# A change to a kernel

A Trainium2 kernel in raw Bass. Each change is traced through the code before it is run; then its result is given, and at the end why.

## The inputs

The reference program's inputs, by name, type and shape:

~~~text
x: float32 [2, 96, 96, 96]
L0_conv_in_proj_w: float32 [384, 96]
L0_conv_off1_w: float32 [192, 192, 3, 3]
L0_conv_off1_b: float32 [192]
L0_conv_bn_gamma: float32 [192]
L0_conv_bn_beta: float32 [192]
L0_conv_bn_mean: float32 [192]
L0_conv_bn_var: float32 [192]
L0_conv_off2_w: float32 [2, 192, 1, 1]
L0_conv_x_proj_weight: float32 [4, 38, 192]
L0_conv_dt_projs_weight: float32 [4, 192, 6]
L0_conv_dt_projs_bias: float32 [4, 192]
L0_conv_A_logs: float32 [768, 16]
L0_conv_Ds: float32 [768]
L0_conv_ln_gamma: float32 [192]
L0_conv_ln_beta: float32 [192]
L0_conv_out_proj_w: float32 [96, 192]
L1_conv_norm_g: float32 [96]
L1_conv_norm_b: float32 [96]
L1_conv_gate_w1: float32 [24, 96]
L1_conv_gate_b1: float32 [24]
L1_conv_gate_w2: float32 [4, 24]
L1_conv_gate_b2: float32 [4]
L1_conv_in_proj_w: float32 [384, 96]
L1_conv_conv_w: float32 [192, 1, 4]
L1_conv_conv_b: float32 [192]
L1_conv_x_proj_w: float32 [38, 192]
L1_conv_dt_proj_w: float32 [192, 6]
L1_conv_dt_proj_b: float32 [192]
L1_conv_A_log: float32 [192, 16]
L1_conv_D: float32 [192]
L1_conv_out_proj_w: float32 [96, 192]
L2_conv_in_proj_w: float32 [384, 96]
L2_conv_conv_w: float32 [192, 1, 3, 3]
L2_conv_conv_b: float32 [192]
L2_conv_x_proj_w: float32 [4, 38, 192]
L2_conv_dt_w: float32 [4, 192, 6]
L2_conv_dt_b: float32 [4, 192]
L2_conv_A_logs: float32 [768, 16]
L2_conv_Ds: float32 [768]
L2_conv_gn_gamma: float32 [192]
L2_conv_gn_beta: float32 [192]
L2_conv_out_proj_w: float32 [96, 192]
L3_conv_in_proj_w: float32 [96, 384]
L3_conv_conv_w: float32 [192, 1, 3, 3]
L3_conv_conv_b: float32 [192]
L3_conv_x_proj_weight: float32 [4, 192, 38]
L3_conv_dt_proj_weight: float32 [4, 192, 6]
L3_conv_dt_proj_bias: float32 [4, 192]
L3_conv_A_log: float32 [192, 16]
L3_conv_D_skip: float32 [192]
L3_conv_ln_gamma: float32 [192]
L3_conv_ln_beta: float32 [192]
L3_conv_out_proj_w: float32 [192, 96]
~~~

## The kernel

This version passes the check below. Parts that the changes do not touch are left out, as marked.

~~~python
from contextlib import ExitStack
import numpy as np
import concourse.bass as bass
from concourse import mybir
F32 = mybir.dt.float32
BF16 = mybir.dt.bfloat16
U16 = mybir.dt.uint16
ALU = mybir.AluOpType
ACT = mybir.ActivationFunctionType
P = 128
IMAGES = 2
CH = 96
HID = 192
TILES = 3
STATES = 16
RANK = 6
DIRS = 4
SIDE = 96
PADDED = SIDE + 2
L = SIDE * SIDE
# ... lines 21 to 25 left out
TAPS = 9
SEQ_TAPS = 4
BC_ROWS = 2 * IMAGES * STATES
DBL_ROWS = BC_ROWS + IMAGES * RANK
PARTS = 3
ONE = 1
RESET_DELTA = 1.0e30
class Phase:
# ... lines 34 to 44 left out
    def ps(self, name, shape, dt=F32):
        return self.stack.enter_context(self.nc.psum_tensor(f"{self.name}_{name}", shape, dt))
# ... lines 47 to 63 left out
CHUNK = MAJORS * SIDE
CHUNKS = L // CHUNK
# ... lines 66 to 97 left out
def norm_gate(nc, x_d, w, out_d, gate_d):
    with Phase(nc, "ng") as ph:
        x, scale, bias = group_norm_head(nc, ph, x_d, w)
        N = SUB
# ... lines 102 to 130 left out
        p_c = ph.ps("p_c", [CH, IMAGES, 512])
        p_v = ph.ps("p_v", [IMAGES, 512])
        p_r = ph.ps("p_r", [CH, IMAGES, 512])
        p_hid = ph.ps("p_hid", [HIDS, 512])
        p_log = ph.ps("p_log", [P, BLOCKS_T * IMAGES, DIRS])
        p_gt = ph.ps("p_gt", [IMAGES * DIRS, 512])
# ... lines 137 to 161 left out
        with ph.block() as block:
# ... lines 163 to 183 left out
            def _(t_):
# ... lines 185 to 195 left out
                def spread(s):
# ... lines 197 to 215 left out
                def transpose(s):
                    t_.wait_ge(soft, (s + 1) * SOFT + ONE)
                    t_.wait_ge(gt_ready, s + ONE)
                    for m in range(BLOCKS_T):
                        last = nc.tensor.transpose(p_gt[:, m * P:(m + 1) * P],
                                                   lg[:, s % DEEP, m * IMAGES:(m + 1) * IMAGES, :].rearrange("p b k -> p (b k)"), eye[:])
                    last.then_inc(transposed, 1)
# ... lines 223 to 226 left out
                for t in range(TURNS):
# ... lines 228 to 231 left out
                    if step(t - 2):
                        spread(t - 2)
# ... lines 234 to 391 left out
def project(nc, l, x_d, w, xs_d, z_d, normed):
    with Phase(nc, f"proj{l}") as ph:
        N = SUB
# ... lines 395 to 399 left out
        HALF = P // 2
# ... lines 401 to 409 left out
        bank = [ph.ps(f"bank{b}", [P, 512]) for b in range(BANKS)]
# ... lines 411 to 420 left out
        def bank_of(s, half, m):
            return bank[(s * 2 * TILES + half * TILES + m) % BANKS]
        with ph.block() as block:
# ... lines 424 to 467 left out
            def _(t):
                def free(s, half, m):
                    n = s * 2 * TILES + half * TILES + m - BANKS
# ... lines 471 to 477 left out
                for s in range(STEPS):
# ... lines 479 to 485 left out
                    for half, done in ((0, xs_psum), (1, z_psum)):
                        for m in range(TILES):
                            free(s, half, m)
                        for b in range(IMAGES):
                            nc.tensor.matmul(bank_of(s, half, b)[:, 0:N], win[:, half, 0, :], src[b], start=True, stop=True).then_inc(done, 1)
                        for b in range(IMAGES):
                            rows = slice(b * HALF, (b + 1) * HALF)
                            last = nc.tensor.matmul(bank_of(s, half, 2)[rows, 0:N], win[:, half, 1 + b, rows], src[b], start=True, stop=True)
# ... lines 494 to 503 left out
def conv_depthwise(nc, l, w, xs_d, u_d):
    with Phase(nc, f"conv{l}") as ph:
        N = SUB
# ... lines 507 to 518 left out
        psum = [ph.ps(f"psum{j}", [P, TILES, 512]) for j in range(2)]
# ... lines 520 to 529 left out
        with ph.block() as block:
# ... lines 531 to 548 left out
            def _(t):
                t.wait_ge(loaded, 16 * 3 + ONE)
                t.wait_ge(edges, 2 + ONE)
                for s in range(STEPS):
                    t.wait_ge(rows_loaded[band(s)], 16 + ONE)
                    t.wait_ge(summed, max(s - 1, 0) * SUMS + ONE)
                    for m in range(TILES):
                        for n, tap in enumerate(PE_TAPS):
# ... lines 557 to 562 left out
            def _(d):
                d.wait_ge(loaded, 16 * 3 + ONE)
                d.wait_ge(edges, 2 + ONE)
                for s in range(STEPS):
                    d.wait_ge(rows_loaded[band(s)], 16 + ONE)
                    d.wait_ge(u_ready, max(s - 1, 0) * TILES + ONE)
                    for n, tap in enumerate(DVE_TAPS):
# ... lines 570 to 591 left out
def conv_sampled(nc, w, xs_d, u_d):
    with Phase(nc, "conv0") as ph:
        N = SUB
# ... lines 595 to 599 left out
        HALF = P // 2
# ... lines 601 to 617 left out
        p_conv = ph.ps("p_conv", [P, TILES, 512])
        p_off = ph.ps("p_off", [OFFS, 512])
        p_frac = [ph.ps(f"p_frac{j}", [P, 2, 512]) for j in range(2)]
# ... lines 621 to 629 left out
        spread = ph.sem("spread")
# ... lines 631 to 634 left out
        with ph.block() as block:
# ... lines 636 to 649 left out
            def _(g):
                g.memset(grid[:, :, 0, :], 0.0).then_inc(edges, 1)
                g.memset(grid[:, :, PADDED - 1, :], 0.0).then_inc(edges, 1)
                for s in range(STEPS):
                    g.wait_ge(tanh_done, s + 1 + ONE)
                    g.wait_ge(spread, max(s - 1, 0) * TILES + ONE)
                    g.tensor_scalar(frac[:, s % 2, :], tanh[:], 0.5, 0.5, ALU.mult, ALU.add).then_inc(frac_ready, 1)
            @block.tensor
            def _(t):
# ... lines 659 to 661 left out
                def convolve_low(s):
                    t.wait_ge(rows_loaded[band(s)], 16 + ONE)
                    t.wait_ge(gelu_done, max(s * TILES - 1, 0) + ONE)
                    for tap in range(TAPS):
                        first, end = tap == 0, tap == TAPS - 1
                        for m in range(2):
                            nc.tensor.matmul(p_conv[:, m, 0:N], taps[:, tap, 0, :], rows_of(s, m, tap), start=first, stop=False)
                        for m in range(2):
                            half = slice(m * HALF, (m + 1) * HALF)
                            last = nc.tensor.matmul(p_conv[:, m, 0:N], taps[half, tap, 1 + m, :], rows_of(s, 2, tap)[half],
                                                    start=False, stop=end)
                            if end:
                                last.then_inc(conv_done, 1)
                def convolve_high(s):
                    t.wait_ge(gelu_done, s * TILES + ONE)
                    for tap in range(TAPS):
                        for m in range(2):
                            half = slice(m * HALF, (m + 1) * HALF)
                            nc.tensor.matmul(p_conv[half, 2, 0:N], taps[:, tap, 3 + m, half], rows_of(s, m, tap),
# ... lines 681 to 690 left out
                def spread_offsets(s, m):
# ... lines 692 to 698 left out
                    last.then_inc(spread, 1)
# ... lines 700 to 735 left out
            def _(d):
# ... lines 737 to 743 left out
                nc.vector.tensor_tensor(tmp[:], shift[:], scale[:], ALU.mult).then_inc(consts, 1)
                d.wait_ge(consts, 6 + ONE)
                nc.vector.tensor_tensor(shift[:], tmp[:], bn[:, 2, :], ALU.add).then_inc(consts, 1)
                d.wait_ge(edges, 2 + ONE)
                for s in range(STEPS):
                    d.wait_ge(rows_loaded[band(s)], 16 + ONE)
                    for m in range(TILES):
                        v = s * TILES + m
                        r0 = s * ROWS + 1
                        fy = p_frac[v % 2][:, 0, 0:N].rearrange("p (r c) -> p r c", c=SIDE)
                        fx = p_frac[v % 2][:, 1, 0:N].rearrange("p (r c) -> p r c", c=SIDE)
                        here = grid[:, m, r0:r0 + ROWS, 1:1 + SIDE]
                        below = grid[:, m, r0 + 1:r0 + 1 + ROWS, 1:1 + SIDE]
                        d.wait_ge(lerp, v * STEP + ONE)
                        nc.vector.tensor_tensor(diff[:], grid[:, m, r0:r0 + ROWS + 1, 2:2 + SIDE],
                                                grid[:, m, r0:r0 + ROWS + 1, 1:1 + SIDE], ALU.subtract).then_inc(lerp, 1)
                        d.wait_ge(spread, v + 1 + ONE)
                        d.wait_ge(lerp, v * STEP + 1 + ONE)
                        nc.vector.tensor_tensor(top[:], diff[:, 0:ROWS, :], fx, ALU.mult).then_inc(lerp, 1)
                        nc.vector.tensor_tensor(bot[:], diff[:, 1:ROWS + 1, :], fx, ALU.mult).then_inc(lerp, 1)
                        d.wait_ge(lerp, v * STEP + 2 + ONE)
                        nc.vector.tensor_tensor(top[:], top[:], here, ALU.add).then_inc(lerp, 1)
                        d.wait_ge(lerp, v * STEP + 3 + ONE)
                        nc.vector.tensor_tensor(bot[:], bot[:], below, ALU.add).then_inc(lerp, 1)
                        d.wait_ge(lerp, v * STEP + 5 + ONE)
                        nc.vector.tensor_tensor(bot[:], bot[:], top[:], ALU.subtract).then_inc(lerp, 1)
                        d.wait_ge(lerp, v * STEP + 6 + ONE)
                        nc.vector.tensor_tensor(bot[:], bot[:], fy, ALU.mult).then_inc(lerp, 1)
                        d.wait_ge(lerp, v * STEP + 7 + ONE)
                        d.wait_ge(u_stored[s % 2], 16 * (s // 2) + ONE)
                        nc.vector.tensor_tensor(u_o[:, s % 2, m, :].rearrange("p (r c) -> p r c", c=SIDE), bot[:], top[:],
                                                ALU.add).then_inc(lerp, 1)
DT_ROWS = (BC_ROWS, 96)
EXP_AND_LN = "natural_log_exp_and_others"
def prepare(nc, l, w, map_d, delta_d, du_d, bc_d):
    with Phase(nc, f"prep{l}") as ph:
        DW = CHUNK
        N = SUB
        PIECES = DW // N
        SLOTS = 3
# ... lines 784 to 790 stand in the diff
        wdt = ph.sb("wdt", [P, DIRS, TILES, P])
        ones = ph.sb("ones", [P, 1])
        dtv = ph.sb("dtv", [P, DTV_SLOTS, N])
# ... lines 794 to 800 stand in the diff
        dbl_done = ph.sem("dbl_done")
        dtv_ready = ph.sem("dtv_ready")
        bc_stored = [ph.sem(f"bc_stored{b}") for b in range(DTV_SLOTS)]
        dt_done = ph.sem("dt_done")
        abs_done = ph.sem("abs_done")
        exp_done = ph.sem("exp_done")
        log_done = ph.sem("log_done")
        delta_ready = ph.sem("delta_ready")
        du_ready = ph.sem("du_ready")
        reset_done = ph.sem("reset_done")
        delta_stored = [ph.sem(f"delta_stored{b}") for b in range(SLOTS)]
        du_stored = [ph.sem(f"du_stored{b}") for b in range(SLOTS)]
        walks = WALKS[l]
        TURN = 2 * CHUNKS if walks[0][0] == "col" else 0
        COPIES = TILES * (2 if walks[0][0] == "window" or walks[0][2] == "snake" else 1)
        grids = [grid[:, m, :].rearrange("p (r c) -> p r c", c=SIDE) for m in range(TILES)]
        def chunk(c):
            return (c + TURN) % ALL
        def place(v):
            c, n = divmod(v, PIECES)
            at = chunk(c) * DW + n * N
            return slice(at, at + N)
        def piece(v):
            c, n = divmod(v, PIECES)
            return useq[:, c % SLOTS, :, n * N:(n + 1) * N]
        with ph.block() as block:
            @block.sync
            def _(sp):
                def load_band(c):
                    sp.dma_start(grid[:, :, c * DW:(c + 1) * DW], map_d[:, :, c * DW:(c + 1) * DW]).then_inc(grid_loaded[c], 16)
                load_band(0)
                sp.dma_start(wx[:], w["wx"]).then_inc(loaded, 16)
                sp.dma_start(ones[:], w["dt_ones"]).then_inc(loaded, 16)
                for q in DT_ROWS:
                    sp.dma_start(wdt[q:q + K], w["wdt"]).then_inc(loaded, 16)
                for c in range(1, 3):
                    load_band(c)
                def store_bc(v):
                    sp.wait_ge(dtv_ready, v + 1 + ONE)
                    sp.dma_start(bc_d[:, place(v)], dtv[0:BC_ROWS, v % DTV_SLOTS, :]).then_inc(bc_stored[v % DTV_SLOTS], 16)
                def store_du(v):
                    sp.wait_ge(du_ready, v + 1 + ONE)
                    sp.dma_start(du_d[:, :, place(v)], piece(v)).then_inc(du_stored[v // PIECES % SLOTS], 16)
                def store_delta(v):
# ... lines 845 to 847 left out
                        sp.wait_ge(delta_ready, v + 1 + ONE)
                    sp.dma_start(delta_d[:, :, place(v)], delta[:, v % SLOTS]).then_inc(delta_stored[v % SLOTS], 16)
                for v in range(2):
                    store_bc(v)
                for v in range(STEPS):
                    if v + 2 < STEPS:
                        store_bc(v + 2)
                    if l != 0:
                        store_delta(v)
                    store_du(v)
                    if l == 0:
                        store_delta(v)
                    if v % 2 == 1 and v // 2 + 3 < CHUNKS:
                        load_band(v // 2 + 3)
                for b in range(DTV_SLOTS):
                    sp.wait_ge(bc_stored[b], 16 * STEPS // DTV_SLOTS + ONE)
                for b in range(SLOTS):
                    sp.wait_ge(delta_stored[b], 16 * STEPS // SLOTS + ONE)
                    sp.wait_ge(du_stored[b], 16 * PIECES * ((ALL - 1 - b) // SLOTS + 1) + ONE)
            @block.gpsimd
            def _(g):
                for c in range(ALL):
                    k, own = divmod(chunk(c), CHUNKS)
                    if c < CHUNKS:
                        g.wait_ge(grid_loaded[c], 16 + ONE)
                    g.wait_ge(du_stored[c % SLOTS], 16 * PIECES * (c // SLOTS) + ONE)
                    for m in range(TILES):
                        for src, dst in walk_pairs(walks[k], own, grids[m], useq[:, c % SLOTS, m, :]):
                            g.tensor_copy(dst, src).then_inc(useq_ready, 1)
            @block.tensor
            def _(t):
                def project(v):
                    if v % PIECES == 0:
                        t.wait_ge(useq_ready, (v // PIECES + 1) * COPIES + ONE)
                    t.wait_ge(dtv_ready, max(v - 1, 0) + ONE)
                    for m in range(TILES):
                        last = nc.tensor.matmul(p_dbl[v % 2][:, 0:N], wx[:, chunk(v // PIECES) // CHUNKS, m, :], piece(v)[:, m, :],
                                                start=(m == 0), stop=(m == 2))
                    last.then_inc(dbl_done, 1)
# ... lines 887 to 897 stand in the diff
                for v in range(STEPS):
                    expand(v)
                    if v + 2 < STEPS:
                        project(v + 2)
            @block.scalar
# ... lines 903 to 915 stand in the diff
                    a.wait_ge(exp_done, v + 1 + ONE)
                    nc.scalar.activation(sp_b[:, v % 2], sp_b[:, v % 2], ACT.Ln, bias=1.0).then_inc(log_done, 1)
                nc.scalar.preload_act_table_set(EXP_AND_LN)
                a.wait_ge(loaded, 16 * 4 + ONE)
                for v in range(2):
                    take(v)
                for v in range(STEPS):
                    magnitude(v)
                    if v + 2 < STEPS:
                        take(v + 2)
                    log_of_sum(v)
            @block.vector
            def _(d):
                def softplus(v):
# ... lines 930 to 936 stand in the diff
                    nc.vector.tensor_tensor(piece(v), delta[:, v % SLOTS], piece(v), ALU.mult).then_inc(du_ready, 1)
                def reset(v):
                    first = -(v % PIECES) * N % WINDOW
                    d.wait_ge(du_ready, v + 1 + ONE)
                    nc.vector.memset(delta[:, v % SLOTS, :, first::WINDOW], RESET_DELTA).then_inc(reset_done, 1)
                for v in range(STEPS):
                    softplus(v)
                    times_u(v)
                    if l == 0:
                        reset(v)
def prepare_causal(nc, l, w, map_d, map_cols, delta_d, du_d, bc_d, useq_d):
    with Phase(nc, f"prep{l}") as ph:
        N = SUB
        PAIR = 2
        MAJ = 8
        DW = MAJ * SIDE
        HALO = SEQ_TAPS - 1
        PER = SIDE // MAJ
        PAIRS = DIRS * PER
        STEPS = PAIRS * PAIR
        SLOTS = 4
# ... lines 958 to 964 stand in the diff
        useq = ph.sb("useq", [P, SLOTS, TILES, DW])
        tapv = ph.sb("tapv", [P, TILES, SEQ_TAPS])
        conv_b = ph.sb("conv_b", [P, TILES])
        wx = ph.sb("wx", [P, TILES, P])
        wdt = ph.sb("wdt", [P, TILES, P])
        ones = ph.sb("ones", [P, 1])
        dtv = ph.sb("dtv", [P, DTV_SLOTS, N])
        sp_b = ph.sb("softplus", [P, PAIR, TILES, N])
        delta = ph.sb("delta", [P, DELTA_SLOTS, TILES, N])
        p_dbl = [ph.ps(f"p_dbl{b}", [P, 512]) for b in range(PAIR)]
        p_dt = [ph.ps(f"p_dt{b}", [P, TILES, 512]) for b in range(PAIR)]
        loaded = ph.sem("loaded")
        grid_loaded = [ph.sem(f"grid_loaded{j}") for j in range(PER)]
        halo_ready = ph.sem("halo_ready")
        raw_ready = ph.sem("raw_ready")
        first_ready = ph.sem("first_ready")
        tapped = [ph.sem(f"tapped{m}") for m in range(TILES)]
        useq_ready = ph.sem("useq_ready")
        useq_stored = [ph.sem(f"useq_stored{b}") for b in range(SLOTS)]
        dbl_done = ph.sem("dbl_done")
        dtv_ready = ph.sem("dtv_ready")
        bc_stored = [ph.sem(f"bc_stored{b}") for b in range(DTV_SLOTS)]
        dt_done = ph.sem("dt_done")
        abs_done = ph.sem("abs_done")
        exp_done = ph.sem("exp_done")
        log_done = ph.sem("log_done")
        delta_ready = ph.sem("delta_ready")
        du_ready = ph.sem("du_ready")
        delta_stored = [ph.sem(f"delta_stored{b}") for b in range(DELTA_SLOTS)]
        du_stored = [ph.sem(f"du_stored{b}") for b in range(SLOTS)]
        walks = WALKS[l]
        grids = [grid[:, m, :].rearrange("p (r c) -> p r c", c=map_cols)[:, :, (map_cols - SIDE) // 2:(map_cols - SIDE) // 2 + SIDE]
                 for m in range(TILES)]
        def pair(j):
            return 0 <= j < PAIRS
        def piece(v):
            j, b = divmod(v, PAIR)
            return useq[:, j % SLOTS, :, b * N:(b + 1) * N]
        def walk(j, m):
# ... lines 1004 to 1012 left out
        with ph.block() as block:
            @block.sync
            def _(sp):
                def store_u(j):
                    sp.wait_ge(useq_ready, j + 1 + ONE)
                    sp.dma_start(useq_d[:, :, j * DW:(j + 1) * DW], useq[:, j % SLOTS]).then_inc(useq_stored[j % SLOTS], 16)
                def store_bc(v):
                    sp.wait_ge(dtv_ready, v + 1 + ONE)
                    sp.dma_start(bc_d[:, v * N:(v + 1) * N], dtv[0:BC_ROWS, v % DTV_SLOTS, :]).then_inc(bc_stored[v % DTV_SLOTS], 16)
                def store_delta(v):
                    sp.wait_ge(delta_ready, v + 1 + ONE)
                    sp.dma_start(delta_d[:, :, v * N:(v + 1) * N], delta[:, v % DELTA_SLOTS]).then_inc(delta_stored[v % DELTA_SLOTS], 16)
                def store_du(v):
                    sp.wait_ge(du_ready, v + 1 + ONE)
                    sp.dma_start(du_d[:, :, v * N:(v + 1) * N], piece(v)).then_inc(du_stored[v // PAIR % SLOTS], 16)
                def load_band(j):
                    band = slice(j * MAJ * map_cols, (j + 1) * MAJ * map_cols)
                    sp.dma_start(grid[:, :, band], map_d[:, :, band]).then_inc(grid_loaded[j], 16)
                for j in range(AHEAD):
                    load_band(j)
                    if j == 0:
# ... lines 1034 to 1037 left out
                        for q in DT_ROWS:
                            sp.dma_start(wdt[q:q + K], w["wdt"][:, 0]).then_inc(loaded, 16)
# ... lines 1040 to 1052 left out
                for b in range(DTV_SLOTS):
                    sp.wait_ge(bc_stored[b], 16 * STEPS // DTV_SLOTS + ONE)
                for b in range(DELTA_SLOTS):
                    sp.wait_ge(delta_stored[b], 16 * STEPS // DELTA_SLOTS + ONE)
                for b in range(SLOTS):
                    sp.wait_ge(useq_stored[b], 16 * PAIRS // SLOTS + ONE)
                    sp.wait_ge(du_stored[b], 16 * STEPS // SLOTS + ONE)
            @block.gpsimd
            def _(g):
                def times_u(v):
                    g.wait_ge(delta_ready, v + 1 + ONE)
                    g.wait_ge(useq_stored[v // PAIR % SLOTS], 16 * (v // PAIR // SLOTS + 1) + ONE)
                    g.wait_ge(dbl_done, v + 1 + ONE)
                    g.tensor_tensor(piece(v), delta[:, v % DELTA_SLOTS], piece(v), ALU.mult).then_inc(du_ready, 1)
# ... lines 1067 to 1086 left out
            def _(t):
# ... lines 1088 to 1093 left out
                def expand(v):
                    t.wait_ge(dtv_ready, v + 1 + ONE)
                    t.wait_ge(delta_ready, max(v - 1, 0) + ONE)
                    for m in range(TILES):
                        q = DT_ROWS[m % 2]
                        last = nc.tensor.matmul(p_dt[v % 2][:, m, 0:N], wdt[q:q + K, m, :], dtv[q:q + K, v % DTV_SLOTS, :],
                                                start=True, stop=True)
                    last.then_inc(dt_done, 1)
# ... lines 1102 to 1110 left out
            def _(a):
                def first_tap(j, m):
                    a.wait_ge(raw_ready, j * TILES + m + 1 + ONE)
                    a.wait_ge(du_stored[j % SLOTS], 16 * PAIR * (j // SLOTS) + ONE)
                    nc.scalar.activation(useq[:, j % SLOTS, m, :], raw[:, m, HALO:HALO + DW], ACT.Identity, bias=conv_b[:, m:m + 1],
                                         scale=tapv[:, m, SEQ_TAPS - 1:SEQ_TAPS]).then_inc(first_ready, 1)
                def silu(j):
                    for m in range(TILES):
                        a.wait_ge(tapped[m], (j + 1) * MULTS + ONE)
                    nc.scalar.activation(useq[:, j % SLOTS], useq[:, j % SLOTS], ACT.Silu).then_inc(useq_ready, 1)
                def take(v):
                    a.wait_ge(dbl_done, v + 1 + ONE)
                    a.wait_ge(dt_done, max(v - DTV_SLOTS + 1, 0) + ONE)
                    a.wait_ge(bc_stored[v % DTV_SLOTS], 16 * (v // DTV_SLOTS) + ONE)
                    nc.scalar.activation(dtv[:, v % DTV_SLOTS, :], p_dbl[v % 2][:, 0:N], ACT.Identity, bias=ones[:]).then_inc(dtv_ready, 1)
                a.wait_ge(loaded, 16 * 6 + ONE)
                for i in range(-AHEAD, PAIRS):
                    if pair(i + 1):
                        nc.scalar.preload_act_table_set(EXP_AND_LN)
                        for v in range((i + 1) * PAIR, (i + 2) * PAIR):
                            a.wait_ge(dt_done, v + 1 + ONE)
                            a.wait_ge(delta_ready, max(v - 1, 0) + ONE)
                            nc.scalar.activation(sp_b[:, v % PAIR], p_dt[v % 2][:, :, 0:N], ACT.Abs).then_inc(abs_done, 1)
                        for v in range((i + 1) * PAIR, (i + 2) * PAIR):
                            a.wait_ge(abs_done, v + 1 + ONE)
                            nc.scalar.activation(sp_b[:, v % PAIR], sp_b[:, v % PAIR], ACT.Exp, scale=-1.0).then_inc(exp_done, 1)
                        for v in range((i + 1) * PAIR, (i + 2) * PAIR):
                            a.wait_ge(exp_done, v + 1 + ONE)
                            nc.scalar.activation(sp_b[:, v % PAIR], sp_b[:, v % PAIR], ACT.Ln, bias=1.0).then_inc(log_done, 1)
# ... lines 1140 to 1150 left out
            def _(d):
                def add_taps(j, m):
                    own = useq[:, j % SLOTS, m, :]
# ... lines 1154 to 1158 left out
                def softplus(v):
# ... lines 1160 to 1162 left out
                    nc.vector.scalar_tensor_tensor(out=delta[:, v % DELTA_SLOTS], in0=p_dt[v % 2][:, :, 0:N], scalar=0.0, in1=sp_b[:, v % PAIR],
# ... lines 1164 to 1175 left out
UNROLL = 4
CHUNK_SLOTS = 2
CPU = P // STATES
GROUPS = P // CPU
QUAD = 32
PER_QUAD = QUAD // CPU
BLOCKS = P // QUAD
UNITS = TILES * GROUPS
# ... lines 1184 to 1194 left out
PAIR = 2
# ... lines 1196 to 1215 left out
def scan(nc, l, w, delta_d, du_d, bc_d, y_d):
    with Phase(nc, f"scan{l}") as ph:
        T = STEP_T
        H = T // 2
        QUARTER = H // 2
# ... lines 1221 to 1224 left out
        rsel = ph.sb("rsel", [P, PER_QUAD, QUAD])
# ... lines 1226 to 1234 left out
        da = [ph.ps(f"da{b}", [P, T]) for b in range(DELTA_BANKS)]
        p_du = ph.ps("p_du", [P, T])
        p_y = [ph.ps(f"p_y{b}", [P, H]) for b in range(2)]
# ... lines 1238 to 1266 left out
        with ph.block() as block:
            @block.sync
            def _(sp):
                def load_first():
                    sources = [(n, src, half) for n, src in enumerate((delta_d, du_d)) for half in range(2)]
                    for j in range(2):
                        for n, src, half in sources:
                            rows = slice((2 * n + half) * QUAD, (2 * n + half + 1) * QUAD)
                            sp.dma_start(dd[rows, 0, 0:1, j, :], src[j * QUAD:(j + 1) * QUAD, 0:1, half * H:(half + 1) * H]).then_inc(first_loaded, 16)
                    for r in (0, IMAGES):
                        sp.dma_start(bc[:, 0, r, :], bc_d[r * STATES:(r + 1) * STATES, 0:T].unsqueeze(1).broadcast_to([STATES, CPU, T])).then_inc(first_loaded, 16)
                    for j in (2, 3, 0, 1):
                        tiles = slice(0, TILES) if j >= 2 else slice(1, TILES)
                        for n, src, half in sources:
                            rows = slice((2 * n + half) * QUAD, (2 * n + half + 1) * QUAD)
                            sp.dma_start(dd[rows, 0, tiles, j, :], src[j * QUAD:(j + 1) * QUAD, tiles, half * H:(half + 1) * H]).then_inc(loaded[0], 16)
                    for r in (1, IMAGES + 1):
                        sp.dma_start(bc[:, 0, r, :], bc_d[r * STATES:(r + 1) * STATES, 0:T].unsqueeze(1).broadcast_to([STATES, CPU, T])).then_inc(loaded[0], 16)
                def load(at, s):
                    for n, src in enumerate((delta_d, du_d)):
                        for half in range(2):
                            rows = slice((2 * n + half) * QUAD, (2 * n + half + 1) * QUAD)
                            for j in range(BLOCKS):
                                sp.dma_start(dd[rows, s, :, j, :], src[j * QUAD:(j + 1) * QUAD, :, bass.ds(at + half * H, H)]).then_inc(loaded[s], 16)
                    for r in range(2 * IMAGES):
                        sp.dma_start(bc[:, s, r, :], bc_d[r * STATES:(r + 1) * STATES, bass.ds(at, T)].unsqueeze(1).broadcast_to([STATES, CPU, T])).then_inc(loaded[s], 16)
                def store(c, at):
                    sp.wait_ge(y_ready, c * EIGHTS + EIGHTS + ONE)
                    for half in range(2):
                        for b in range(2):
                            sp.dma_start(y_d[b * 64:(b + 1) * 64, :, bass.ds(at + half * H, H)],
                                         y[half * 64:(half + 1) * 64, b::2, :]).then_inc(y_stored, 16)
# ... lines 1299 to 1339 left out
            def _(a):
                def constants_of(chunk, s):
                    a.wait_ge(da_ready, nth(chunk * UNITS, -UNITS) + ONE)
                    a.wait_ge(kept, nth(chunk * UNITS, -UNITS) + ONE)
                    nc.scalar.activation(a_cur[:, s, :], a_all[:, bass.ds(chunk, 1), :].rearrange("p k u -> p (k u)"), ACT.Copy,
# ... lines 1345 to 1360 left out
                def rounds(r, first, last):
                    q = r * ROUND
                    for u in range(ROUND):
# ... lines 1364 to 1374 left out
                        if u % UNITS == UNITS // 2 and not (last and u > ROUND - UNITS):
                            chunk = r * UNROLL + (u // UNITS + 1)
                            constants_of(chunk, (u // UNITS + 1) % CHUNK_SLOTS)
# ... lines 1378 to 1398 left out
            def _(t):
                def spread(dst, n, u, half):
                    s, (m, j, i) = u // UNITS % CHUNK_SLOTS, unit(u % UNITS)
                    rows = slice((2 * n + half) * QUAD, (2 * n + half + 1) * QUAD)
                    return nc.tensor.matmul(dst[:, half * H:(half + 1) * H], ssel[rows, i, :], dd[rows, s, m, j, :],
                                            start=True, stop=True)
                def spread_share(r, u):
                    spread(p_du, 1, u, 0)
                    spread(p_du, 1, u, 1).then_inc(share_spread, 1)
                def keep_busy(n):
                    nc.tensor.matmul(p_y[n % 2][:, 0:ACTIVE], ssel[:, 0, :], nought[:], start=False, stop=False)
                def reduce(r, u, part):
                    n = u // EIGHT
                    cols = slice(part * QUARTER, (part + 1) * QUARTER)
# ... lines 1413 to 1418 left out
                    for half in range(2):
                        for v in range(u, u + PAIR):
                            _, j, i = unit(v % UNITS)
                            at = half * 64 + j % 2 * QUAD
                            last = nc.tensor.matmul(p_y[n % 2][at:at + QUAD, cols], rsel[:, i, :],
                                                    hc[:, v % HC_SLOTS, half * H + part * QUARTER:half * H + (part + 1) * QUARTER],
# ... lines 1425 to 1429 left out
                def rounds(r, first, last):
                    q = r * ROUND
                    for u in range(ROUND):
# ... lines 1433 to 1438 left out
                        if not shared(u):
                            t.wait_ge(share_copied, r * SHARES + (shares(u) + 1) + ONE)
                            spread(p_du, 1, u, 0)
                            spread(p_du, 1, u, 1).then_inc(du_spread, 1)
# ... lines 1443 to 1450 left out
                        spread(da[u % DELTA_BANKS], 0, u, 0)
                        spread(da[u % DELTA_BANKS], 0, u, 1).then_inc(delta_spread, 1)
# ... lines 1453 to 1501 left out
def merge(nc, l, w, u_d, useq_d, gate_d, y_d, ym_d, stat_d):
    with Phase(nc, f"merge{l}") as ph:
        gated = l == 1
        DW = CHUNK
# ... lines 1506 to 1510 left out
        if gated:
# ... lines 1512 to 1514 left out
            p_gate = [ph.ps(f"p_gate{j}", [P, 3, 512]) for j in range(2)]
# ... lines 1516 to 1527 left out
        spread = ph.sem("spread")
# ... lines 1529 to 1534 left out
        PER = DIRS * CHUNKS
        ALL = TILES * PER
        Y_LOADS = 16 * (2 if gated else 1)
        def where(n):
            m, c = divmod(n, PER)
            return m, *divmod(c, CHUNKS)
# ... lines 1541 to 1546 left out
        with ph.block() as block:
            @block.sync
            def _(sp):
                def load(n):
                    m, k, c = where(n)
                    at = (k * CHUNKS + c) * DW
                    sp.dma_start(y[:, n % DEEP, :], y_d[:, m, at:at + DW]).then_inc(y_loaded[n % DEEP], 16)
                    if gated:
                        sp.dma_start(us[:, n % DEEP, :], useq_d[:, m, at:at + DW]).then_inc(y_loaded[n % DEEP], 16)
# ... lines 1556 to 1584 left out
            if gated:
                @block.tensor
                def _(t):
                    t.wait_ge(consts, 48 + ONE)
                    g3 = gate[:].rearrange("p (r c) -> p r c", c=SIDE)
                    for n in range(ALL):
# ... lines 1591 to 1604 left out
                        last.then_inc(spread, 1)
# ... lines 1606 to 1624 left out
            def _(d):
                d.wait_ge(consts, (48 if gated else 16) + ONE)
                nc.vector.tensor_reduce(dsum[:], dskip[:], mybir.AxisListType.X, ALU.add).then_inc(dsum_ready, 1)
                for n in range(ALL):
                    m, k, c = where(n)
                    d.wait_ge(y_loaded[n % DEEP], (n // DEEP + 1) * Y_LOADS + ONE)
                    if gated:
# ... lines 1632 to 1635 left out
                        d.wait_ge(spread, n + 1 + ONE)
# ... lines 1637 to 1654 left out
def finish(nc, l, w, x_d, ym_d, z_d, stat_d, out_d):
    with Phase(nc, f"fin{l}") as ph:
        N = SUB
        STEPS = L // N
        DEEP = 4
        HALF = P // 2
# ... lines 1661 to 1666 left out
        if stat_d is not None:
# ... lines 1668 to 1676 left out
            p_a = ph.ps("p_a", [P, TILES, 2])
        p_o = [ph.ps(f"p_o{j}", [CH, IMAGES, 512]) for j in range(2)]
# ... lines 1679 to 1688 left out
        with ph.block() as block:
            @block.sync
            def _(sp):
                def load(s):
                    at, j = s * N, s % DEEP
                    sp.dma_start(ym[:, j], ym_d[:, :, at:at + N]).then_inc(ym_loaded[j], 16)
                    sp.dma_start(z[:, j], z_d[:, :, at:at + N]).then_inc(ym_loaded[j], 16)
                    sp.dma_start(x[:, j], x_d[:, :, at:at + N].rearrange("b c n -> c b n")).then_inc(x_loaded[j], 16)
# ... lines 1697 to 1710 left out
            def _(t):
                t.wait_ge(consts, 16 * N_CONST + ONE)
                if stat_d is not None:
                    t.wait_ge(head, 3 + ONE)
                    for m in range(TILES):
                        for n, (src, blk) in enumerate(FEED_AVG[m]):
# ... lines 1717 to 1719 left out
                for s in range(STEPS):
# ... lines 1721 to 1724 left out
                    for b in range(IMAGES):
                        rows = slice(b * HALF, (b + 1) * HALF)
# ... lines 1727 to 1783 left out
def merge_finish_ln(nc, l, w, x_d, u_d, y_d, z_d, out_d):
    with Phase(nc, f"fin{l}") as ph:
        N = SUB
# ... lines 1787 to 1789 left out
        HALF = P // 2
        DW = CHUNK
# ... lines 1792 to 1804 left out
        PER = DIRS * CHUNKS
        ALL = TILES * PER
        def where(n):
            m, c = divmod(n, PER)
            return m, *divmod(c, CHUNKS)
# ... lines 1810 to 1824 left out
        p_c = ph.ps("p_c", [P, TILES, 512])
        p_r = ph.ps("p_r", [P, TILES, 512])
        p_o = ph.ps("p_o", [CH, IMAGES, 512])
# ... lines 1828 to 1844 left out
        with ph.block() as block:
            @block.sync
            def _(sp):
                def load_piece(n):
                    m, k, c = where(n)
                    at = (k * CHUNKS + c) * DW
                    sp.dma_start(y[:, n % Y_DEEP, :], y_d[:, m, at:at + DW]).then_inc(piece_loaded[n % Y_DEEP], 16)
# ... lines 1852 to 1888 left out
            def _(t):
# ... lines 1890 to 1896 left out
                def spread(s):
                    t.wait_ge(inv_ready, s + 1 + ONE)
                    t.wait_ge(scaled, s + ONE)
                    for m in range(TILES):
                        rows = slice(m * QUAD, (m + 1) * QUAD) if m < 2 else slice(HALF, P)
                        nc.tensor.matmul(p_r[:, m, 0:N], gamma[rows, :], rs[rows, :], start=True, stop=True).then_inc(scale_spread, 1)
                def centre_y(s):
# ... lines 1904 to 1908 left out
                    for b in range(IMAGES):
                        rows = slice(b * HALF, (b + 1) * HALF)
                        nc.tensor.matmul(p_c[:, b, 0:N], centre[rows, 1 + b, :], y[rows, 2, :], start=False,
                                         stop=True).then_inc(centred, 1)
                    for b in range(IMAGES):
                        cols = slice(b * HALF, (b + 1) * HALF)
                        nc.tensor.matmul(p_c[cols, 2, 0:N], centre[:, 3 + b, cols], y[:, b, :], start=True, stop=False)
                    nc.tensor.matmul(p_c[:, 2, 0:N], centre[:, 5, :], y[:, 2, :], start=False, stop=True).then_inc(centred, 1)
                def project_out(s):
# ... lines 1918 to 1921 left out
                    for b in range(IMAGES):
                        rows = slice(b * HALF, (b + 1) * HALF)
# ... lines 1924 to 1927 left out
                for s in range(STEPS + 3):
                    if 0 <= s - 1 < STEPS:
                        square_sum(s - 1)
                    if 0 <= s - 2 < STEPS:
                        spread(s - 2)
# ... lines 1933 to 2002 left out
def merge_finish(nc, l, w, x_d, u_d, y_d, z_d, out_d):
    with Phase(nc, f"fin{l}") as ph:
        N = SUB
# ... lines 2006 to 2008 left out
        HALF = P // 2
        DW = CHUNK
# ... lines 2011 to 2023 left out
        PER = DIRS * CHUNKS
        ALL = TILES * PER
        def where(n):
            m, c = divmod(n, PER)
            return m, *divmod(c, CHUNKS)
# ... lines 2029 to 2046 left out
        p_a = ph.ps("p_a", [P, TILES, 2])
        p_o = [ph.ps(f"p_o{j}", [CH, IMAGES, 512]) for j in range(2)]
# ... lines 2049 to 2058 left out
        with ph.block() as block:
            @block.sync
            def _(sp):
                def load_piece(n):
                    m, k, c = where(n)
                    at = (k * CHUNKS + c) * DW
                    sp.dma_start(y[:, n % Y_DEEP, :], y_d[:, m, at:at + DW]).then_inc(piece_loaded[n % Y_DEEP], 16)
# ... lines 2066 to 2102 left out
            def _(t):
                t.wait_ge(consts, 16 * N_CONST + ONE)
                t.wait_ge(head, 3 + ONE)
                for m in range(TILES):
                    for n, (src, blk) in enumerate(FEED_AVG[m]):
# ... lines 2108 to 2110 left out
                for s in range(STEPS):
# ... lines 2112 to 2115 left out
                    for b in range(IMAGES):
                        rows = slice(b * HALF, (b + 1) * HALF)
# ... lines 2118 to 2190 left out
def program(nc, w, x_in, x_out, layers):
# ... lines 2192 to 2207 left out
    for n, l in enumerate(layers):
# ... lines 2209 to 2231 left out
LO, HI = slice(0, P), slice(P, HID)
HH = HID - P
def per_tile(v):
    v = np.asarray(v)
    both = np.concatenate([v[HI], v[HI]], 0)
    return np.ascontiguousarray(np.stack([v[LO], v[LO], both], 1))
def blocks6(m):
    out = np.zeros((P, 6, P), np.float32)
# ... lines 2240 to 2247 left out
def diagonals(taps):
    n = taps.shape[1]
    out = np.zeros((P, n, 2, P), np.float32)
# ... lines 2251 to 2256 left out
def in_proj_layout(m):
    out = np.zeros((P, 2, 3, P), np.float32)
    for half in range(2):
        part = m[:, half * HID:(half + 1) * HID]
        out[:CH, half, 0] = part[:, LO]
        out[:CH, half, 1, :HH] = part[:, HI]
        out[:CH, half, 2, HH:] = part[:, HI]
    return out
def x_proj_layout(m):
    out = np.zeros((P, DIRS, TILES, DBL_ROWS), np.float32)
    for k in range(DIRS):
        dt, b, c = m[k, :RANK].T, m[k, RANK:RANK + STATES].T, m[k, RANK + STATES:].T
        for img in range(IMAGES):
            rows = slice(0, P), slice(img * HH, (img + 1) * HH)
            for part, width, base in ((b, STATES, 0), (c, STATES, 2 * STATES), (dt, RANK, 4 * STATES)):
                cols = slice(base + img * width, base + (img + 1) * width)
                out[rows[0], k, img, cols] = part[LO]
                out[rows[1], k, 2, cols] = part[HI]
    return out
def dt_layout(m):
    out = np.zeros((IMAGES * RANK, DIRS, TILES, P), np.float32)
    for k in range(DIRS):
        for img in range(IMAGES):
            rows = slice(img * RANK, (img + 1) * RANK)
# ... lines 2281 to 2283 left out
def out_proj_layout(m):
    out = np.zeros((P, 3, CH), np.float32)
# ... lines 2286 to 2289 left out
def constants():
    c = {}
    c["c_eye"] = np.eye(P, dtype=np.float32)
    c["c_avg"] = np.kron(np.eye(CH // GROUP), np.full((GROUP, GROUP), 1.0 / GROUP)).astype(np.float32)
    c["c_centre96"] = np.eye(CH, dtype=np.float32) - np.float32(1.0 / CH)
    mean_image = np.zeros((CH, IMAGES, IMAGES), np.float32)
# ... lines 2296 to 2298 left out
    ones = np.zeros((P, 1), np.float32)
    for q in DT_ROWS:
        ones[q + IMAGES * RANK] = 1
    c["c_dt_ones"] = ones
    c["c_avg6"] = blocks6(np.full((HID, HID), 1.0 / HID, np.float32))
    c["c_centre6"] = blocks6(np.eye(HID, dtype=np.float32) - np.float32(1.0 / HID))
    mean2 = np.zeros((P, TILES, IMAGES), np.float32)
    mean2[:, 0, 0] = mean2[:, 1, 1] = mean2[:HH, 2, 0] = mean2[HH:, 2, 1] = 1.0 / HID
    quads = np.zeros((P, TILES, P), np.float32)
    for q in range(P // QUAD):
        quads[:, :, q * QUAD] = mean2[:, :, q % IMAGES]
    c["c_mean_quads"] = quads
    ssel = np.zeros((P // QUAD, PER_QUAD, CPU, PER_QUAD, STATES, CPU), np.float32)
    rsel = np.zeros((STATES, CPU, PER_QUAD, PER_QUAD, CPU), np.float32)
# ... lines 2313 to 2317 left out
    c["c_rsel"] = rsel.reshape(P, PER_QUAD, QUAD)
    gsel = np.zeros((IMAGES, DIRS, DIRS, TILES, P), np.float32)
# ... lines 2320 to 2322 left out
        gsel[0, k, k, 2, :HH] = 1
        gsel[1, k, k, 2, HH:] = 1
    c["c_gsel"] = gsel.reshape(IMAGES * DIRS, DIRS, TILES, P)
    osel = np.zeros((IMAGES, 2, 2, TILES, P), np.float32)
    for axis in range(2):
        osel[0, axis, axis, 0, :] = 1
        osel[1, axis, axis, 1, :] = 1
        osel[0, axis, axis, 2, :HH] = 1
        osel[1, axis, axis, 2, HH:] = 1
    off_sel = np.zeros((OFF_ROWS[1] + IMAGES * 2, 2, TILES, P), np.float32)
    for q in OFF_ROWS:
        off_sel[q:q + IMAGES * 2] = osel.reshape(IMAGES * 2, 2, TILES, P)
    c["c_off_sel"] = off_sel
    return c
def a_layout(a):
    rows = np.stack([per_tile(a[k]) for k in range(DIRS)], 0)
    out = np.zeros((STATES, CPU, DIRS, UNITS), np.float32)
    for u in range(UNITS):
        m, j, i = unit(u)
        at = j * QUAD + i * CPU
        out[:, :, :, u] = rows[:, at:at + CPU, m, :].transpose(2, 1, 0)
    return out.reshape(P, DIRS, UNITS)
def image_rows(v):
    out = np.zeros((IMAGES, TILES, P), np.float32)
    out[0, 0] = out[1, 1] = v[LO]
    out[0, 2, :HH] = out[1, 2, HH:] = v[HI]
    return out
def by_dir(v):
    return np.ascontiguousarray(np.stack([per_tile(v[k]) for k in range(DIRS)], 1))
def layouts(i, layers):
    w = dict(constants())
    def same(v):
        return np.stack([v] * DIRS, 0)
    def common(l, win, wx, wdt, dtb, alog, dskip, wo, gb):
        w[f"l{l}_win"] = in_proj_layout(win)
        w[f"l{l}_wx"] = x_proj_layout(wx)
        w[f"l{l}_wdt"] = dt_layout(wdt)
        w[f"l{l}_dtb"] = by_dir(dtb)
        twice = np.zeros((P, DIRS, TILES, P), np.float32)
        twice[:, :, :, 0:DBL_ROWS] = w[f"l{l}_wx"]
# ... lines 2363 to 2369 stand in the diff
        gamma = per_tile(gb[0])
        w[f"l{l}_ln_spread"] = np.zeros((P, P), np.float32)
        for m in range(2):
            w[f"l{l}_ln_spread"][m * QUAD] = gamma[:, m]
        w[f"l{l}_ln_spread"][2 * QUAD, :HH] = gamma[:HH, 2]
        w[f"l{l}_ln_spread"][3 * QUAD, HH:] = gamma[HH:, 2]
        w[f"l{l}_ln_gb"] = np.ascontiguousarray(np.stack([per_tile(gb[0]), per_tile(gb[1])], 1))
    if 0 in layers:
        g = {k[8:]: v for k, v in i.items() if k.startswith("L0_conv_")}
        common(0, g["in_proj_w"].T, g["x_proj_weight"], g["dt_projs_weight"], g["dt_projs_bias"],
               g["A_logs"].reshape(DIRS, HID, STATES), g["Ds"].reshape(DIRS, HID), g["out_proj_w"].T,
               (g["ln_gamma"], g["ln_beta"]))
        w["l0_taps"] = np.ascontiguousarray(np.stack(
            [blocks6(g["off1_w"][:, :, t // 3, t % 3].T) for t in range(TAPS)], 1))
        w["l0_bn"] = np.ascontiguousarray(np.stack(
            [per_tile(g[n]) for n in ("off1_b", "bn_gamma", "bn_beta", "bn_mean", "bn_var")], 1))
        off = g["off2_w"].reshape(2, HID).T
        ow = np.zeros((P, TILES, OFF_ROWS[1] + IMAGES * 2), np.float32)
        for q in OFF_ROWS:
            ow[:, 0, q:q + 2] = off[LO]
            ow[:, 1, q + 2:q + 4] = off[LO]
            ow[:HH, 2, q:q + 2] = off[HI]
            ow[HH:, 2, q + 2:q + 4] = off[HI]
        w["l0_off_w"] = ow
    if 1 in layers:
        g = {k[8:]: v for k, v in i.items() if k.startswith("L1_conv_")}
        common(1, g["in_proj_w"].T, same(g["x_proj_w"]), same(g["dt_proj_w"]), same(g["dt_proj_b"]),
               same(g["A_log"]), same(g["D"]), g["out_proj_w"].T, (g["D"], g["D"]))
        w["l1_tapv"] = per_tile(g["conv_w"].reshape(HID, SEQ_TAPS))
        w["l1_conv_b"] = per_tile(g["conv_b"])
        w["l1_norm_gb"] = np.ascontiguousarray(np.stack([g["norm_g"], g["norm_b"]], 1))
        w["l1_norm_rows"] = np.zeros((IMAGES, IMAGES, CH), np.float32)
        for img in range(IMAGES):
            w["l1_norm_rows"][img, img] = g["norm_g"]
        rows = np.zeros((GATE_ROWS, CH), np.float32), np.zeros((GATE_ROWS, DIRS), np.float32), np.zeros((GATE_ROWS, 1), np.float32)
        for row, own in zip(rows, (g["gate_w1"], g["gate_w2"].T, g["gate_b1"].reshape(GATE_HID, 1))):
            row[:GATE_HID] = own
        w["l1_gate_w1"] = np.ascontiguousarray(rows[0].T)
        w["l1_gate_w2"] = np.zeros((IMAGES * GATE_ROWS, IMAGES * DIRS), np.float32)
# ... lines 2409 to 2427 left out
def build(nc, w, layers):
    f32 = mybir.dt.from_np(np.dtype(np.float32))
# ... lines 2430 to 2446 left out
~~~

## The check

Each version is built for the chip and then run in the instruction-level simulator with its race detector on. The run must end, and the outputs must be finite and agree with the reference within bounds. A version can fail by a data race, a semaphore race, a deadlock, NaN or inf, wrong values, a read of memory that it has not written, or a refusal by the build. The simulator fills memory that was never written with NaN and refuses most reads of bytes that still belong to an earlier tile.

## Change 1, to the kernel above

~~~diff
--- before.py
+++ after.py
@@ -784,7 +784,7 @@
         DTV_SLOTS = 4
         ALL = DIRS * CHUNKS
         STEPS = ALL * PIECES
-        K = IMAGES * RANK + 1
+        K = QUAD
         grid = ph.sb("grid", [P, TILES, L])
         useq = ph.sb("useq", [P, SLOTS, TILES, DW])
         wx = ph.sb("wx", [P, DIRS, TILES, P])
@@ -794,7 +794,8 @@
         sp_b = ph.sb("softplus", [P, 2, TILES, N])
         delta = ph.sb("delta", [P, SLOTS, TILES, N])
         p_dbl = [ph.ps(f"p_dbl{b}", [P, 512]) for b in range(2)]
-        p_dt = [ph.ps(f"p_dt{b}", [P, TILES, 512]) for b in range(2)]
+        p_dt = [ph.ps(f"p_dt{b}", [P, TILES * 512]) for b in range(2)]
+        RUNS = ((0, 0, 384), (1, 512, 768), (0, 384, 512), (1, 768, 1024), (0, 1024, 1152))
         loaded = ph.sem("loaded")
         grid_loaded = [ph.sem(f"grid_loaded{c}") for c in range(CHUNKS)]
         useq_ready = ph.sem("useq_ready")
@@ -887,11 +888,11 @@
                 def expand(v):
                     t.wait_ge(dtv_ready, v + 1 + ONE)
                     t.wait_ge(delta_ready, max(v - 1, 0) + ONE)
-                    for m in range(TILES):
-                        q = DT_ROWS[m % 2]
-                        last = nc.tensor.matmul(p_dt[v % 2][:, m, 0:N], wdt[q:q + K, chunk(v // PIECES) // CHUNKS, m, :],
-                                                dtv[q:q + K, v % DTV_SLOTS, :], start=True, stop=True)
-                    last.then_inc(dt_done, 1)
+                    for side, at, end in RUNS:
+                        q, m = DT_ROWS[side], at // N
+                        cols = slice(at - m * N, end - m * N)
+                        nc.tensor.matmul(p_dt[v % 2][:, at:end], wdt[q:q + K, chunk(v // PIECES) // CHUNKS, m, :],
+                                         dtv[q:q + K, v % DTV_SLOTS, cols], start=True, stop=True).then_inc(dt_done, 1)
                 t.wait_ge(loaded, 16 * 4 + ONE)
                 for v in range(2):
                     project(v)
@@ -903,13 +904,13 @@
             def _(a):
                 def take(v):
                     a.wait_ge(dbl_done, v + 1 + ONE)
-                    a.wait_ge(dt_done, max(v - DTV_SLOTS + 1, 0) + ONE)
+                    a.wait_ge(dt_done, max(v - DTV_SLOTS + 1, 0) * len(RUNS) + ONE)
                     a.wait_ge(bc_stored[v % DTV_SLOTS], 16 * (v // DTV_SLOTS) + ONE)
                     nc.scalar.activation(dtv[:, v % DTV_SLOTS, :], p_dbl[v % 2][:, 0:N], ACT.Identity, bias=ones[:]).then_inc(dtv_ready, 1)
                 def magnitude(v):
-                    a.wait_ge(dt_done, v + 1 + ONE)
+                    a.wait_ge(dt_done, (v + 1) * len(RUNS) + ONE)
                     a.wait_ge(delta_ready, max(v - 1, 0) + ONE)
-                    nc.scalar.activation(sp_b[:, v % 2], p_dt[v % 2][:, :, 0:N], ACT.Abs).then_inc(abs_done, 1)
+                    nc.scalar.activation(sp_b[:, v % 2], p_dt[v % 2][:, 0:TILES * N].rearrange("p (m n) -> p m n", m=TILES), ACT.Abs).then_inc(abs_done, 1)
                 def log_of_sum(v):
                     a.wait_ge(abs_done, v + 1 + ONE)
                     nc.scalar.activation(sp_b[:, v % 2], sp_b[:, v % 2], ACT.Exp, scale=-1.0).then_inc(exp_done, 1)
@@ -930,7 +931,7 @@
                     d.wait_ge(log_done, v + 1 + ONE)
                     d.wait_ge(delta_stored[v % SLOTS], 16 * (v // SLOTS) + ONE)
                     d.wait_ge(du_ready, max(v - SLOTS + 1, 0) + ONE)
-                    nc.vector.scalar_tensor_tensor(out=delta[:, v % SLOTS], in0=p_dt[v % 2][:, :, 0:N], scalar=0.0, in1=sp_b[:, v % 2],
+                    nc.vector.scalar_tensor_tensor(out=delta[:, v % SLOTS], in0=p_dt[v % 2][:, 0:TILES * N].rearrange("p (m n) -> p m n", m=TILES), scalar=0.0, in1=sp_b[:, v % 2],
                                                    op0=ALU.max, op1=ALU.add).then_inc(delta_ready, 1)
                 def times_u(v):
                     d.wait_ge(delta_ready, v + 1 + ONE)
@@ -958,7 +959,7 @@
         DELTA_SLOTS = 3
         DTV_SLOTS = 4
         AHEAD = 4
-        K = IMAGES * RANK + 1
+        K = QUAD
         MULTS = SEQ_TAPS - 1
         grid = ph.sb("grid", [P, TILES, SIDE * map_cols])
         raw = ph.sb("raw", [P, TILES, HALO + DW])
@@ -2363,7 +2364,10 @@
         for q in DT_ROWS:
             twice[:, :, :, q:q + IMAGES * RANK] = w[f"l{l}_wx"][:, :, :, BC_ROWS:]
         w[f"l{l}_wx"] = twice
-        w[f"l{l}_wdt"] = np.concatenate([w[f"l{l}_wdt"], w.pop(f"l{l}_dtb").transpose(1, 2, 0)[None]], 0)
+        spread = np.zeros((QUAD, DIRS, TILES, P), np.float32)
+        spread[:IMAGES * RANK] = w[f"l{l}_wdt"]
+        spread[IMAGES * RANK] = w.pop(f"l{l}_dtb").transpose(1, 2, 0)
+        w[f"l{l}_wdt"] = spread
         w[f"l{l}_alog"] = a_layout(alog)
         w[f"l{l}_dskip"] = np.ascontiguousarray(by_dir(dskip).transpose(0, 2, 1))
         w[f"l{l}_wo"] = out_proj_layout(wo)
~~~

### Trace

1. The diff, in order.
- `prepare`: `K` goes from `IMAGES * RANK + 1` = 13 to `QUAD` = 32. It sizes the `wdt` loads and both operands of `expand`.
- `p_dt[b]`: `[P, TILES, 512]` becomes `[P, TILES * 512]`. A new list `RUNS` has five (side, start, end) entries.
- `expand`: five matmuls over column runs replace three over `m`. `dt_done` rises by 5 per step, formerly 1.
- `take` and `magnitude`: the `dt_done` thresholds are multiplied by `len(RUNS)`. `magnitude` reads columns 0 to `TILES * N`, viewed as `p m n`.
- `softplus`: the same new view for `in0`.
- `prepare_causal`: `K` = 32 as well; its `expand` is otherwise unchanged.
- `layouts`: `l{l}_wdt` becomes a 32-row array: 12 weight rows, one bias row, zeros below.

2. The value of N. `SUB` is not printed, but `prepare_causal` fixes it: `DW = MAJ * SIDE` = 768 is split by `piece` into `PAIR` = 2 slices of N. Its 96 steps of N columns also cover 4 × 9216. Both give N = 384, so `TILES * N` = 1152, the last end in `RUNS`.

3. The runs by hand, with `m = at // N` and `cols = slice(at - m * N, end - m * N)`.
- (0, 0, 384): m 0, cols 0 to 384, rows 64 on, bank 0 of the buffer.
- (1, 512, 768): m 1, cols 128 to 384, rows 96 on, bank 1.
- (0, 384, 512): m 1, cols 0 to 128, rows 64 on, bank 0.
- (1, 768, 1024): m 2, cols 0 to 256, rows 96 on, bank 1.
- (0, 1024, 1152): m 2, cols 256 to 384, rows 64 on, bank 2.
The output widths 384, 256, 128, 256, 128 match the moving widths, and their union is 0 to 1152 with no gap or overlap. No run crosses a multiple of 512, so each output lies in one bank. Column `m * 384 + n` receives direction weights of tile m and token n, which is exactly what `p (m n) -> p m n` reads back.

4. Can two row tiles write one bank at once? The Trainium skill's PSUM page says that different row tiles writing one bank × quadrant together collide and that software must keep them apart. `DT_ROWS` is (64, 96), so side 0 and side 1 are different row tiles. Side 0 writes banks 0 and 2, side 1 only bank 1. Bank 0 is shared by runs 1 and 3, both side 0; bank 1 by runs 2 and 4, both side 1. Step v + 1 uses the other buffer's three banks, and `project` writes `p_dbl`, which has its own banks. `RUNS` therefore leaves no pair from different row tiles in one bank.

5. Does `start=True` on run 3 damage run 1? It clears written bits across bank 0, not the data, as the same page states. Run 1 is a finished single-matmul group (`start=True, stop=True`) and nothing accumulates onto it later. Runs 2 and 4 in bank 1 behave the same way. The 384 values of run 1 remain readable.

6. Space. `p_dbl` takes 2 banks and `p_dt` 2 × 1536 × 4 = 12288 bytes, 6 banks, so 8 in all, as before. `wdt` in SBUF keeps its shape. Rows 96 to 128 are the top of the partition range, so `wdt[q:q + K]` and `dtv[q:q + K, ...]` stay inside. Start rows 64 and 96 are legal row positions.

7. Are the newly read rows written? `wdt[q:q+K]` takes all 32 rows of the array, rows 64 to 95 and 96 to 127, without overlap; the load count is still two, so `16 * 4` stands. The source has shape (32, DIRS, TILES, P); for the causal version `w["wdt"][:, 0]` is (32, TILES, P). The bias row is index 12, and `ones[q + IMAGES * RANK] = 1` sets the matching row of `dtv`.

8. What of `dtv` rows 77 to 95 and 109 to 127, which the old K never read? In `prepare`, `take` writes `dtv[:, ...]` on all partitions from `p_dbl[...][:, 0:N]`, whose matmuls use all P columns of `wx`. The `twice` array starts as zeros, fills columns 0 to 75 and 96 to 107, so those extra columns give 0, and the bias from `dt_ones` is 0 there too. The `wdt` rows facing them are also zero. The products add 0 and no NaN. In `prepare_causal`, `take` has the same full-partition write; the `wx` tile there is `[P, TILES, P]`, its load and projection matmul are left out.

9. Semaphore counts. Aside from `ONE`, `magnitude(0)` waits 5, reached after the five runs of step 0. `magnitude(1)` waits 10, `magnitude(48)` 245, and `magnitude(95)` 480, the final total of 96 × 5. `take(4)` reuses slot 0 and waits (4 − 4 + 1) × 5 = 5, the end of `expand(0)`; `take(95)` waits 92 × 5 = 460, the end of `expand(91)`, the last reader of slot 3. Could a wait be met by a later step's increments instead? The TensorE page says MATMULs start and complete in program order, so a count of 5(v + 1) means steps 0 to v are finished. The printed `dt_done` waits of `prepare` are just these two, and both are scaled. `prepare_causal` has its own semaphore, still one per step.

10. Buffer reuse and progress. `expand(2)` waits `delta_ready` 1, so `softplus(0)` has read `p_dt[0]`, and it ran after `log_done` 1, hence after `magnitude(0)`. For v = 50 the wait is 49, covering `softplus(48)`; for v = 95 it is 94, covering `softplus(93)`. On the scalar queue `magnitude(v)` precedes `take(v + 2)`, whose wait of (v − 1) × 5 is already below the count just seen. `project(v + 2)` follows `expand(v)`, as before. No cycle appears.

11. Are the new reads legal? ScalarE reads 1152 contiguous fp32 of PSUM across two bank boundaries. The advanced-details page says trn2 allows one instruction to read several banks, and the previous strided view also covered three. `scalar_tensor_tensor` still has one PSUM tensor, with `sp_b` in SBUF, and all shapes are (128, 3, 384). The matmul has 32 rows, 128 stationary columns and at most 384 moving columns.

12. Names. `QUAD` is a module name defined below `prepare`, resolved at the call. `spread` in `common` is a fresh local. `last` in `expand` has no remaining use; `project` sets its own. `w.pop(f"l{l}_dtb").transpose(1, 2, 0)` is (DIRS, TILES, P), which fits `spread[12]`.

13. Weighing. No fault was found on any schedule. The riskiest new access is a pair of runs from both row tiles inside one buffer, closed by the `RUNS` line, which gives side 1 only columns 512 to 1024, bank 1. Next is the wider K, closed by zero-filled `spread` and `twice` with full-partition `take`. The forecast is that the version passes.

Verdict before the run: it passes the check (chance of passing: 90 in 100).

### Result

The version passed the check. It also gave the right result on a Trainium2 chip.

## Why change 1 passed

A near version failed with a data race:

~~~text
PsumBankConflict: PSUM bank conflict (core 0): PE WRITE(prep0_p_dt0) and the earlier PE WRITE(prep0_p_dt0) both use PSUM bank 4, partitions 0-31, and nothing orders them: the earlier instruction is PE instruction #1930 and engine PE is only synchronized with PE instructions through #1924. PSUM collision: two Tensor Engine matmuls from different row tiles (stationary operands at SBUF partitions 64 and 96, tiling mode 32x128) write the same PSUM bank quadrant (partitions 0-127 and 0-127) without ordering. The PE array runs different row tiles of one tiling mode concurrently; on trn2 this is NRT error 1004 (PSUM_COLLISION) at 4 or more fp32 columns per matmul and silently wrong sums at 1-2 colu [cut]
~~~

From that version to this one (the hunks that bear on the fault; 2 others are left out):

~~~diff
--- before.py
+++ after.py
@@ -795,5 +795,6 @@
         delta = ph.sb("delta", [P, SLOTS, TILES, N])
         p_dbl = [ph.ps(f"p_dbl{b}", [P, 512]) for b in range(2)]
-        p_dt = [ph.ps(f"p_dt{b}", [P, TILES, 512]) for b in range(2)]
+        p_dt = [ph.ps(f"p_dt{b}", [P, TILES * 512]) for b in range(2)]
+        RUNS = ((0, 0, 384), (1, 512, 768), (0, 384, 512), (1, 768, 1024), (0, 1024, 1152))
         loaded = ph.sem("loaded")
         grid_loaded = [ph.sem(f"grid_loaded{c}") for c in range(CHUNKS)]
@@ -888,13 +889,9 @@
                     t.wait_ge(dtv_ready, v + 1 + ONE)
                     t.wait_ge(delta_ready, max(v - 1, 0) + ONE)
-                    k = chunk(v // PIECES) // CHUNKS
-                    for m, q in enumerate(DT_ROWS):
-                        nc.tensor.matmul(p_dt[v % 2][:, m, 0:N], wdt[q:q + K, k, m, :], dtv[q:q + K, v % DTV_SLOTS, :],
-                                         start=True, stop=True)
-                    for half, q in enumerate(DT_ROWS):
-                        cols = slice(half * (N // 2), (half + 1) * (N // 2))
-                        last = nc.tensor.matmul(p_dt[v % 2][:, 2, cols], wdt[q:q + K, k, 2, :], dtv[q:q + K, v % DTV_SLOTS, cols],
-                                                start=True, stop=True)
-                    last.then_inc(dt_done, 1)
+                    for side, at, end in RUNS:
+                        q, m = DT_ROWS[side], at // N
+                        cols = slice(at - m * N, end - m * N)
+                        nc.tensor.matmul(p_dt[v % 2][:, at:end], wdt[q:q + K, chunk(v // PIECES) // CHUNKS, m, :],
+                                         dtv[q:q + K, v % DTV_SLOTS, cols], start=True, stop=True).then_inc(dt_done, 1)
                 t.wait_ge(loaded, 16 * 4 + ONE)
                 for v in range(2):
~~~

The easiest place to break was two column runs from different row tiles meeting in one PSUM bank. `DT_ROWS` is (64, 96), so `side` picks the row tile. `RUNS` gives side 0 columns 0 to 512 and 1024 to 1152, and side 1 columns 512 to 1024. At 512 fp32 per bank, side 0 writes only the buffer's first and third banks and side 1 only its second. Step v + 1 uses the other buffer.

The near version split the third tile by row tile: `p_dt[v % 2][:, 2, cols]` for each `half, q in enumerate(DT_ROWS)`. Both halves, from SBUF partitions 64 and 96, went into the third bank of one buffer with nothing between them. The message names two PE writes to `prep0_p_dt0`, bank 4, partitions 64 and 96. With `p_dbl` in the two banks before, bank 4 is likely that third bank, so the two `half` matmuls are the likely pair.

The rule comes from the PSUM skill page and the message: two TensorE writes from different row tiles of one tiling mode into one bank × quadrant, without ordering, collide, and software must keep them apart. The flat `p_dt` with `RUNS` does so by bank, without a wait. The 1152 columns are still covered once each, and no run crosses a 512 boundary.

The trace in hindsight. The forecast was right. Step 4 decided it: it sorted the five runs by `DT_ROWS` side and bank and found no pair from different row tiles in one bank, which is the very hazard that the near version met. Steps 3, 8 and 9 recount correctly: 384 + 256 + 128 + 256 + 128 = 1152, `twice` fills columns 0 to 75 and 96 to 107, and the last `magnitude` wait is 96 × 5 = 480 besides `ONE`. Step 8 left the causal `wx` load and projection open, because those lines are left out; the pass settles that doubt for the simulator, and the chip run gave the right result. Step 4 examined only `prepare`; in the printed causal `expand`, each `m` has its own bank.

To carry over. When small-K matmuls are split over row tiles, list for each PSUM bank the start partitions of every stationary operand that writes it: disjoint columns in one bank do not keep two row tiles apart, while separate banks do.
